# A change to a kernel

A Trainium2 kernel in raw Bass. Each change is traced through the code before it is run; then its result is given, and at the end why.

## The inputs

From the reference program:

~~~python
kernel_name = 'mk_decoder_postln_d1_seqx_r4_4f60dd'
~~~

The reference program's inputs, by name, type and shape:

~~~text
x: float32 [4, 512, 256]
ctx_1024: float32 [4, 512, 256]
L0_attn_q_w: float32 [256, 256]
L0_attn_k_w: float32 [256, 256]
L0_attn_v_w: float32 [256, 256]
L0_attn_b_w: float32 [4, 256]
L0_attn_convq_w: float32 [256, 4]
L0_attn_convk_w: float32 [256, 4]
L0_attn_convv_w: float32 [256, 4]
L0_attn_fir_s: float32 [4, 64, 3]
L0_attn_fir_l: float32 [4, 64, 31]
L0_attn_fir_wd: float32 [4, 64, 64]
L0_attn_g1_w: float32 [512, 316]
L0_attn_g1_b: float32 [512]
L0_attn_g2_w: float32 [20, 512]
L0_attn_g2_b: float32 [20]
L0_attn_value_bias: float32 [4]
L0_attn_log_temp: float32 [4]
L0_attn_floor_logit: float32 [4]
L0_attn_onorm_w: float32 [64]
L0_attn_o_w: float32 [256, 256]
L0_xattn_Wq: float32 [256, 256]
L0_xattn_bq: float32 [256]
L0_xattn_Wk: float32 [256, 256]
L0_xattn_bk: float32 [256]
L0_xattn_Wv: float32 [256, 256]
L0_xattn_bv: float32 [256]
L0_xattn_Wo: float32 [256, 256]
L0_xattn_bo: float32 [256]
L0_ffn_w_gate: int32 [768, 256]
L0_ffn_w_up: int32 [768, 256]
L0_ffn_w_down: int32 [256, 768]
~~~

## The kernel

This version passes the check below. Parts that the changes do not touch are left out, as marked.

~~~python
from contextlib import ExitStack
import numpy as np
import concourse.bass as bass
from concourse import mybir
F32 = mybir.dt.float32
I32 = mybir.dt.int32
F32R = mybir.dt.float32r
ALU = mybir.AluOpType
ACT = mybir.ActivationFunctionType
AX = mybir.AxisListType
P = 128
B, L, D = 4, 512, 256
H, DK = 4, 64
KT = D // P
TT = L // P
BT = B * TT
NJ = L // DK
CONV_K, FIR_S, FIR_L, FIR_W = 4, 3, 31, 64
LEVELS = 6
GH = 2 * D
NG = 5
HID = 768
MF = HID // P
XH, XD = 16, 16
TOPK = 6
PIECE = 8
NPIECE = D // PIECE
TOEP_BUFS = 4
HALF = L // 2
# ... lines 30 to 35 stand in the diff
    c["ident"] = np.eye(P)
    row, col = i[:, None] % DK, i[None, :] % DK
    c["above"] = (row < col)
    c["mask_upper"] = (i[None, :] >= i[:, None])
    c["level0"] = -((row % 2 == 1) & (col == row - 1)).astype(float)
    c["ident2"] = (row == col)
    c["blocks"] = (i[:, None] // DK == i[None, :] // DK)
    lev = np.zeros((P, LEVELS - 1, DK // 2))
    for k in range(1, LEVELS):
        even = i[:DK][(i[:DK] >> k) % 2 == 0]
        lev[:, k - 1, :] = ((row >> k) % 2 == 1) & ((row >> (k + 1)) == (even[None, :] >> (k + 1)))
    c["levels"] = lev.reshape(P, -1)
    heads = np.zeros((P, KT, COLS + 12))
    for m in range(KT):
        heads[i, m, 12 + 2 * m + i // DK] = 1.0
    c["heads"] = heads
    sel = np.zeros((4, B, NJ, 2, 4, B, NJ // 2))
    for par in range(2):
        sel[:, :, par::2, par] = np.eye(4 * B * (NJ // 2)).reshape(4, B, NJ // 2, 4, B, NJ // 2)
    c["select"] = sel
    t = np.arange(HALF)
    f = np.arange(P)
    dft, inv = np.zeros((HALF, 4, P)), np.zeros((P, 4, HALF))
    for par in range(2):
        w = 2 * np.pi * ((2 * f + par)[None, :] * t[:, None] % L) / L
        dft[:, 2 * par], dft[:, 2 * par + 1] = np.cos(w), -np.sin(w)
        inv[:, 2 * par], inv[:, 2 * par + 1] = 2 * np.cos(w).T / L, -2 * np.sin(w).T / L
    dft[:, 1, 0] = (-1.0) ** t
    inv[0, 0], inv[0, 1] = 1.0 / L, (-1.0) ** t / L
    c["dft"] = dft.reshape(2, P, 4 * P).transpose(1, 0, 2).reshape(P, -1)
    c["idft"] = inv.reshape(P, -1)
    z = np.ones((P, 2, XH)); z[0, 0] = 0.0
    c["not_dc"] = z.reshape(P, -1)
    c["is_dc"] = (1.0 - z).reshape(P, -1)
    row = np.zeros((P, P)); row[0, 0] = L
    c["dc_row"] = row
    return {n: np.ascontiguousarray(a.astype(np.float32).reshape(P, -1)) for n, a in c.items()}
LATE_CONST = ("dft", "idft", "not_dc", "is_dc", "dc_row")
class Signal:
    def __init__(self, sem, per_round, base=0):
        self.sem, self.n, self.base = sem, per_round, base
    def at(self, rnd, k):
        return rnd * self.n + (self.base + k)
    def two_before(self, rnd):
        return rnd * self.n + (self.base - self.n)
def carve(arena, sizes, at=0):
    out = {}
    for name, shape in sizes.items():
        n = int(np.prod(shape))
        v = arena[:, at:at + n]
        if len(shape) == 2:
            v = v.rearrange("p (a b) -> p a b", a=shape[0])
        elif len(shape) == 3:
            v = v.rearrange("p (a b c) -> p a b c", a=shape[0], b=shape[1])
        elif len(shape) == 4:
            v = v.rearrange("p (a b c d) -> p a b c d", a=shape[0], b=shape[1], c=shape[2])
        out[name] = v
        at += n
    assert at <= arena.shape[1], (at, arena.shape)
# ... lines 95 to 115 left out
def layer(nc, dr, out):
    ctx = ExitStack()
    with ctx:
        def sb(name, shape, dt=F32):
            return ctx.enter_context(nc.sbuf_tensor(name, shape, dt))
        def signals(stage, names, free, pair=False):
            return {n: Signal(nc.alloc_semaphore(name=f"{n}_{stage}"), k, (k * pair + 1) if n in free else 0)
                    for n, k in names.items()}
        def give_back(*of):
            nc.clear_and_free_semaphores([x.sem for sig in of for x in sig])
        banks = ctx.enter_context(nc.psum_tensor("bank", [P, 8, 512], F32))
        bank = [banks[:, i, :] for i in range(8)]
        def next_at():
            return (nc.sbuf_base + 31) // 32 * 32
        def rounded(name, width, at):
            return nc.alloc_sbuf_tensor_at(name, [P, width], F32R, offset=at)[:, :]
        first_ctx_in = Signal(ctx.enter_context(nc.semaphore("first_ctx_in")), 0)
        first_ceo = Signal(ctx.enter_context(nc.semaphore("first_ceo")), 0)
        v_win_at = next_at()
        v_win = sb("v_win", [P, 2, BT, D])
        short = sb("short", [P, BT, D])
        delta = sb("delta", [P, BT, D])
        arena_at = next_at()
        arena = sb("arena", [P, 30624])
        const_shapes = {n: a.shape[1] for n, a in shape_constants().items() if n not in LATE_CONST}
        const = {n: sb("c_" + n, [P, w]) for n, w in const_shapes.items()}
        ident = const["ident"]
        levels = const["levels"][:, :].rearrange("p (k c) -> p k c", k=LEVELS - 1)
        late = carve(v_win[:, :, :, :].rearrange("p two t c -> p (two t c)"), {
            "dft": (2, 4 * P), "idft": (4, HALF), "xq_w": (KT, D), "xkv_w": (KT, 2 * D), "xo_w": (KT, D),
            "ffn_int": (2, KT * HID)})
        FFN_INT = 2 * 4 * P + 4 * HALF + KT * D + KT * 2 * D + KT * D
        late.update(carve(arena, {"not_dc": (2, XH), "is_dc": (2, XH), "dc_row": (1, P)}, at=30416))
        dft, idft, xq_w, xkv_w, xo_w = (late[n] for n in ("dft", "idft", "xq_w", "xkv_w", "xo_w"))
        not_dc, is_dc, dc_row = (late[n] for n in ("not_dc", "is_dc", "dc_row"))
        qkv_at = next_at()
        qkv_w = sb("qkv_w", [P, KT, 3 * D])
        ffn = [late["ffn_int"][:, 0, :], late["ffn_int"][:, 1, :], qkv_w[:, :, :].rearrange("p k n -> p (k n)")]
        first_ctx, ceo_0 = ffn[2][:, 2 * D:6 * D].rearrange("p (t c) -> p t c", t=TT), ffn[2][:, 0:4 * D]
        ffn_w = [rounded("w_gate", KT * HID, v_win_at + 4 * FFN_INT), rounded("w_up", KT * HID, v_win_at + 4 * (FFN_INT + KT * HID)),
                 rounded("w_down", KT * HID, qkv_at)]
        wg, wu = (w.rearrange("p (k n) -> p k n", k=KT) for w in ffn_w[0:2])
        wd = ffn_w[2].rearrange("p (k n) -> p k n", k=MF)
        stats = sb("stats", [P, BT, NG, 3, H])
        unused = sb("unused", [P, 2, DK])
        def stat_of(b, n, s):
            return stats[:, bass.ds(b * TT, TT), n, s, :]
        ffn_in = Signal(ctx.enter_context(nc.semaphore("ffn_in")), 0)
        ffn_ready = Signal(ctx.enter_context(nc.semaphore("ffn_ready")), 0)
        beta_w = sb("beta_w", [P, KT, COLS])
        conv_w = sb("conv_w", [P, 6, CONV_K])
        short_w = sb("short_w", [P, KT, FIR_S])
        g1x_w = carve(arena, {"g1x_w": (KT, GH)}, at=B * NJ * D)["g1x_w"]
        g1s_w = sb("g1s_w", [P, GH])
        g1_bias = sb("g1_bias", [P, GH // P])
        g2_w = sb("g2_w", [P, GH // P, COLS])
        onorm = sb("onorm", [P, 1])
        ow_w = sb("ow_w", [P, KT, D])
        xq_b = sb("xq_b", [P, D])
        xkv_b = sb("xkv_b", [P, 2 * D])
        xo_b = sb("xo_b", [P, D])
        g2_bias = sb("g2_bias", [P, NG * H])
        gate_par = sb("gate_par", [P, 3, H])
        inv_temp = sb("inv_temp", [P, H])
        inv_temp5 = sb("inv_temp5", [P, H, NG])
        floor = sb("floor", [P, H])
# ... lines 182 to 187 stand in the diff
        loaded = Signal(ctx.enter_context(nc.semaphore("loaded")), 0)
        ready = Signal(ctx.enter_context(nc.semaphore("ready")), 0)
        scratch = sb("scratch", [P, 1])[:]
        n_loads = [0]
        WL = B * NJ * D
        filtered = arena[:, 0:WL].rearrange("p (f t c) -> p f t c", f=2, c=D)
        SHORT, DELTA, PLAIN, WIDE, LONG = range(NG)
        TOEP = 2 * DK * PIECE
        toep = [arena[:, WL + i * TOEP:WL + (i + 1) * TOEP].rearrange("p (f c) -> p f c", c=PIECE) for i in range(TOEP_BUFS)]
        A2 = carve(arena, {
            "xT": (KT, L), "kq": (2, 4, L), "k_tok": (2, TT, D), "v_sc": (TT, D),
            "above": (TT, 2, KT, DK), "cross": (TT, 2, KT, DK), "atT": (TT, 2, KT, P), "X": (TT, 2, KT, DK),
            "XT": (TT, 2, P), "Z": (2, 2, 4, DK // 2), "full": (TT, 2, KT, P),
            "S": (2, KT, P), "ss": (32,), "ks": (16,), "C": (16,), "root": (TT, H), "rn": (2, 2 * TT, H), "th": (16,),
            "v_piece": (2, PIECE, B * NJ), "fir_s": (4, DK)},
            at=WL + TOEP_BUFS * TOEP)
        s2 = signals(2, {
            "xT_in": 16, "proj": 4, "tap_last": 4, "conv": 12, "silu": 4, "squares": 2, "beta_mm": 1, "beta_rows": 1, "beta_rows_out": 1, "ssq_mm": 1, "q_rows": 1, "q_rows_out": 1,
            "k_turned": 2, "k_out": 2, "beta_th": 1, "beta_out": 1, "ss_eps": 1, "norms": 2, "c_steps": 5,
            "k_scaled": 2, "k_back": 2, "kT_out": 2, "gram": 2, "cross_out": 2,
            "attn_mm": 2, "attn_out": 4, "v_scaled": 1, "z_mm": 10, "z_out": 10, "w_mm": 10, "x_out": 24,
            "x_turned": 10, "xt_out": 12, "end_mm": 6, "full_out": 6, "ks_mm": 3, "r_out": 3,
            "u_mm": 4, "u_out": 4, "s_mm": 3, "s_out": 3, "o_mm": 4, "o_out": 4, "squared": 0, "job_red": 0, "rows_sq": 0, "rows_red": 0, "corner": 0,
            "v_copied": 1, "fir_mm": 1, "windows_out": 1, "turn_mm": 1, "fir_out": 1}, ())
        toep_in = [ctx.enter_context(nc.semaphore(f"toep_in{i}")) for i in range(TOEP_BUFS)]
        heads = const["heads"][:, :].rearrange("p (m c) -> p m c", m=KT)
        by_token = lambda x: x.rearrange("p (t c) -> p t c", t=TT)
        def load_keys_xT(sp, b):
            sp.dma_start(A2["xT"], dr["xT"][b].rearrange("(k p) t -> p k t", p=P)).then_inc(s2["xT_in"].sem, 16)
        def load_toep(sp, piece):
            i = piece % TOEP_BUFS
            for f in range(2):
                src = dr[("toep_w", "toep_l")[f]][piece]
                src = bass.AP(src.tensor, src.offset, [[PIECE, P], [1, DK * PIECE]])
                sp.dma_start(toep[i][:, f * DK:(f + 1) * DK, :].rearrange("p f c -> p (f c)"), src).then_inc(toep_in[i], 16)
        at1 = WL + TOEP_BUFS * TOEP + KT * L
        A1 = [carve(arena, {"xT": (KT, L), "acc": (KT, L), "sh": (KT, L), "v_sq": (KT, L), "sh_sq": (KT, L), "rows": (P,)},
                    at=at1 + u * 5248) for u in range(2)]
        vT = [carve(arena, {"vT": (KT, DK + L)}, at=at1 + 2 * 5248 + b * KT * (DK + L))["vT"] for b in range(B)]
        s1 = signals(1, {
            "xT_in0": 16, "xT_in1": 16, "proj": 2, "tap_last": 2, "conv": 6, "silu": 2, "v_turned": 4, "sh_turned": 2,
            "v_out": 4, "sh_out": 2, "sh_conv": 6, "v_squared": 2, "sh_squared": 2, "sums": 1, "rows_out": 1, "rows_turned": 1,
            "sums_out": 1, "pads": 0}, ())
        def tap_one(nc, acc, src, m, j):
            return nc.vector.scalar_tensor_tensor(out=acc[:, j:L], in0=src[:, 0:L - j],
                                                  scalar=conv_w[:, m, CONV_K - 1 - j:CONV_K - j], in1=acc[:, j:L],
                                                  op0=ALU.mult, op1=ALU.add)
        v_bank, sums_bank = (lambda n: bank[n % 3]), bank[3]
        first_kq, key_bank = A2["kq"][:, 0, :, :], (lambda m: bank[m % 3])
        with nc.Block() as block:
            @block.sync
            def _(sp):
                def load_xT(b):
                    sp.dma_start(A1[b % 2]["xT"], dr["xT"][b].rearrange("(k p) t -> p k t", p=P))\
                        .then_inc(s1[f"xT_in{b % 2}"].sem, 16)
                def load(dst, src):
# ... lines 244 to 257 stand in the diff
                load(beta_w[:, :, 0:H], dr["b_wT"].rearrange("(k p) n -> p k n", p=P))
                load(g2_w[:, :, 0:NG * H], dr["g2_wT"].rearrange("(k p) n -> p k n", p=P))
                load(onorm[0:DK, :], dr["onorm"].rearrange("(p a) -> p a", a=1))
                load(onorm[DK:P, :], dr["onorm"].rearrange("(p a) -> p a", a=1))
                load(ow_w[:], dr["o_wT"].rearrange("(k p) n -> p k n", p=P))
                load(xq_b[0:1, :], dr["xq_b"].rearrange("(a n) -> a n", a=1))
                load(xkv_b[0:1, :], dr["xkv_b"].rearrange("(a n) -> a n", a=1))
# ... lines 265 to 273 stand in the diff
            @block.tensor
            def _(pe):
                turned_bank = lambda w: bank[4 + w % 2]
                def project(n):
                    b, m = n // KT, n % KT
                    if m == 0:
                        pe.wait_ge(s1[f"xT_in{b % 2}"].sem, s1[f"xT_in{b % 2}"].at(b // 2, 16))
                    if n >= 3:
                        pe.wait_ge(s1["conv"].sem, 3 * (n - 2))
                    for k in range(KT):
                        i = nc.tensor.matmul(v_bank(n)[:], qkv_w[:, k, (m + 4) * P:(m + 5) * P], A1[b % 2]["xT"][:, k, :],
                                             start=(k == 0), stop=(k == KT - 1))
                    i.then_inc(s1["proj"].sem, 1)
                def turn_v(b):
                    pe.wait_ge(s1["silu"].sem, s1["silu"].at(b, 2))
                    for w in range(4):
                        if b or w >= 2:
                            pe.wait_ge(s1["v_out"].sem, 4 * b + w - 1)
                        for j in range(2):
                            for k in range(KT):
                                c = (2 * w + j) * DK
                                i = nc.tensor.transpose(turned_bank(w)[:, j * D + k * P:j * D + (k + 1) * P],
                                                        vT[b][:, k, c:c + P], ident[:])
                        i.then_inc(s1["v_turned"].sem, 1)
                def turn_short(b):
                    pe.wait_ge(s1["sh_conv"].sem, s1["sh_conv"].at(b, 6))
                    for i2 in range(2):
                        if b:
                            pe.wait_ge(s1["sh_out"].sem, s1["sh_out"].at(b - 1, i2 + 1))
                        for t in range(2):
                            for k in range(KT):
                                i = nc.tensor.transpose(bank[6 + i2][:, t * D + k * P:t * D + (k + 1) * P],
                                                        A1[b % 2]["sh"][:, k, (2 * i2 + t) * P:(2 * i2 + t + 1) * P], ident[:])
                        i.then_inc(s1["sh_turned"].sem, 1)
                def head_sums(b):
                    if b == 0:
                        pe.wait_ge(loaded.sem, 16 * n_loads[0])
                    pe.wait_ge(s1["v_squared"].sem, s1["v_squared"].at(b, 2))
                    pe.wait_ge(s1["sh_squared"].sem, s1["sh_squared"].at(b, 2))
                    if b:
                        pe.wait_ge(s1["sums_out"].sem, s1["sums_out"].at(b - 1, 1))
                    a1 = A1[b % 2]
                    rows = (a1["sh"], a1["sh_sq"], vT[b][:, :, DK:], a1["v_sq"])
                    for j in range(4):
                        for m in range(KT):
                            for t in range(TT):
                                i = nc.tensor.matmul(sums_bank[COLS * t:COLS * (t + 1), 0:P], heads[:, m, 12 - 4 * j:12 - 4 * j + COLS],
                                                     rows[j][:, m, t * P:(t + 1) * P], start=(j == 0 and m == 0),
                                                     stop=(j == 3 and m == KT - 1))
                    i.then_inc(s1["sums"].sem, 1)
                def turn_sums(b):
                    pe.wait_ge(s1["rows_out"].sem, s1["rows_out"].at(b, 1))
                    nc.tensor.transpose(sums_bank[:, P:2 * P], A1[b % 2]["rows"], ident[:]).then_inc(s1["rows_turned"].sem, 1)
# ... lines 327 to 332 stand in the diff
                    for k in range(KT):
# ... lines 334 to 343 stand in the diff
                project(6)
                turn_short(0)
                head_sums(0)
                turn_short(1)
                project(7)
                turn_sums(0)
                head_sums(1)
                turn_v(2)
                turn_sums(1)
                project_keys(0)
                project_keys(1)
                turn_v(3)
                project_keys(2)
                turn_short(2)
                turn_short(3)
                project_keys(3)
# ... lines 360 to 366 stand in the diff
                        if b >= 2:
                            act.wait_ge(s1["silu"].sem, s1["silu"].at(b - 2, 2))
                        a(A1[b % 2]["acc"][:, m, :], v_bank(KT * b + m)[:], ACT.Copy, scale=conv_w[:, m + 4, CONV_K - 1:CONV_K])\
                            .then_inc(s1["tap_last"].sem, 1)
                def silus(b):
                    for m in range(KT):
                        act.wait_ge(s1["conv"].sem, s1["conv"].at(b, 3 * m + 3))
                        a(vT[b][:, m, DK:], A1[b % 2]["acc"][:, m, :], ACT.Silu).then_inc(s1["silu"].sem, 1)
                def v_squares(b):
                    for m in range(KT):
                        act.wait_ge(s1["silu"].sem, s1["silu"].at(b, m + 1))
                        a(A1[b % 2]["v_sq"][:, m, :], vT[b][:, m, DK:], ACT.Square).then_inc(s1["v_squared"].sem, 1)
                def short_squares(b):
                    for m in range(KT):
                        act.wait_ge(s1["sh_conv"].sem, s1["sh_conv"].at(b, 3 * m + 3))
                        a(A1[b % 2]["sh_sq"][:, m, :], A1[b % 2]["sh"][:, m, :], ACT.Square).then_inc(s1["sh_squared"].sem, 1)
                def v_out(b):
                    for w in range(4):
                        act.wait_ge(s1["v_turned"].sem, s1["v_turned"].at(b, w + 1))
                        nc.scalar.copy(v_win[:, :, b * TT + w, :],
                                       bank[4 + w % 2][:].rearrange("p (t c) -> p t c", t=2)).then_inc(s1["v_out"].sem, 1)
                def short_out(b):
                    for i2 in range(2):
                        act.wait_ge(s1["sh_turned"].sem, s1["sh_turned"].at(b, i2 + 1))
                        nc.scalar.copy(short[:, b * TT + 2 * i2:b * TT + 2 * i2 + 2, :],
                                       bank[6 + i2][:].rearrange("p (t c) -> p t c", t=2)).then_inc(s1["sh_out"].sem, 1)
                def rows_out(b):
                    act.wait_ge(s1["sums"].sem, s1["sums"].at(b, 1))
                    nc.scalar.copy(A1[b % 2]["rows"], sums_bank[:, 0:P]).then_inc(s1["rows_out"].sem, 1)
                def sums_out(b):
                    act.wait_ge(s1["rows_turned"].sem, s1["rows_turned"].at(b, 1))
                    nc.scalar.copy(stats[:, b * TT:(b + 1) * TT, SHORT:PLAIN + 1:2, 0:2, :].rearrange("p t n s h -> p t n (s h)"),
                                   by_token(sums_bank[:, P:2 * P])[:, :, 0:16].rearrange("p t (n c) -> p t n c", n=2))\
                        .then_inc(s1["sums_out"].sem, 1)
                def key_tap_last(m):
                    act.wait_ge(s2["proj"].sem, m + 1)
                    if m == 0:
                        act.wait_ge(s1["silu"].sem, s1["silu"].at(2, 2))
                    a(first_kq[:, m, :], key_bank(m)[:], ACT.Copy, scale=conv_w[:, m, CONV_K - 1:CONV_K]).then_inc(s2["tap_last"].sem, 1)
                def key_silu(m):
                    act.wait_ge(s2["conv"].sem, 3 * m + 3)
                    a(first_kq[:, m, :], first_kq[:, m, :], ACT.Silu).then_inc(s2["silu"].sem, 1)
                taps_last(0)
                taps_last(1)
                silus(0)
                v_out(0)
                silus(1)
                taps_last(2)
                v_out(1)
                v_squares(0)
                short_squares(0)
                short_out(0)
                v_squares(1)
                taps_last(3)
                rows_out(0)
                short_squares(1)
                sums_out(0)
                short_out(1)
                silus(2)
                silus(3)
                v_out(2)
                rows_out(1)
                key_tap_last(0)
                sums_out(1)
                key_tap_last(1)
                v_out(3)
                key_tap_last(2)
                short_out(2)
                key_silu(0)
                short_out(3)
                key_tap_last(3)
                key_silu(1)
                key_silu(2)
                key_silu(3)
# ... lines 441 to 447 stand in the diff
                        for j in range(1, CONV_K):
                            if j == 1:
                                dve.wait_ge(s1["tap_last"].sem, s1["tap_last"].at(b, m + 1))
                            else:
                                dve.wait_ge(s1["conv"].sem, s1["conv"].at(b, 3 * m + j - 1))
                            tap_one(nc, A1[b % 2]["acc"][:, m, :], v_bank(KT * b + m), m + 4, j).then_inc(s1["conv"].sem, 1)
                def short_conv(b):
                    dve.wait_ge(s1["silu"].sem, s1["silu"].at(b, 2))
                    if b >= 2:
                        dve.wait_ge(s1["sums"].sem, s1["sums"].at(b - 2, 1))
                    for k in range(KT):
                        for j in range(FIR_S):
                            src = vT[b][:, k, DK - j:DK - j + L]
                            w = short_w[:, k, FIR_S - 1 - j:FIR_S - j]
                            if j == 0:
                                v.tensor_scalar(A1[b % 2]["sh"][:, k, :], src, w, None, ALU.mult).then_inc(s1["sh_conv"].sem, 1)
                                continue
                            dve.wait_ge(s1["sh_conv"].sem, s1["sh_conv"].at(b, FIR_S * k + j))
                            v.scalar_tensor_tensor(out=A1[b % 2]["sh"][:, k, :], in0=src, scalar=w, in1=A1[b % 2]["sh"][:, k, :],
                                                   op0=ALU.mult, op1=ALU.add).then_inc(s1["sh_conv"].sem, 1)
# ... lines 468 to 473 stand in the diff
                    for j in range(1, CONV_K):
                        if j == 1:
                            dve.wait_ge(s2["tap_last"].sem, m + 1)
                        else:
                            dve.wait_ge(s2["conv"].sem, 3 * m + j - 1)
                        tap_one(nc, first_kq[:, m, :], key_bank(m), m, j).then_inc(s2["conv"].sem, 1)
            @block.gpsimd
            def _(pool):
                g = nc.gpsimd
                for b in range(B):
                    g.memset(vT[b][:, 0, 0:DK], 0.0).then_inc(s1["pads"].sem, 1)
                    g.memset(vT[b][:, 1, 0:DK], 0.0).then_inc(s1["pads"].sem, 1)
                g.memset(beta_w[:], 0.0).then_inc(s1["pads"].sem, 1)
                g.memset(g2_w[:], 0.0).then_inc(s1["pads"].sem, 1)
                g.memset(g1s_w[:], 0.0).then_inc(s1["pads"].sem, 1)
                g.memset(xq_b[:], 0.0).then_inc(s1["pads"].sem, 1)
                g.memset(xkv_b[:], 0.0).then_inc(s1["pads"].sem, 1)
                g.memset(half_exp[:, 0, :], -0.5).then_inc(s1["pads"].sem, 1)
                g.memset(half_exp[:, 1, :], 0.5).then_inc(s1["pads"].sem, 1)
        A3 = []
        for u in range(2):
            a3 = carve(arena, {
                "xT": (KT, L), "statT": (L,),
                "hdnT": (GH // P, L), "lgr": (P,), "lg": (TT, H, NG), "mx": (TT, H), "w": (TT, H, NG),
                "sq_b": (1024,), "x": (TT, D), "pv": (TT, D), "ps": (TT, D), "pd": (TT, D), "onT": (KT, L), "ssh": (TT * H,),
                "rh": (TT * H,), "ln": (TT, 6), "mv": (TT, 2), "ve": (TT,), "rs": (TT,), "nm": (TT,)}, at=B * NJ * D + KT * GH + u * 10600)
            a3["pwl"] = a3["hdnT"].rearrange("p k c -> p (k c)").rearrange("p (f t c) -> p f t c", t=TT, f=2)
            a3["on"], a3["xr"] = a3["pv"], a3["ps"]
            A3.append(a3)
        s3 = signals(3, {
            "xT3_in0": 16, "xT3_in1": 16, "x3_in0": 16, "x3_in1": 16, "last_sq": 0, "last_red": 0, "small": 0, "roots": 0, "st_zero": 0,
            "last_root": 0, "st_turned": 1, "st_out": 1, "hdn_mm": 4, "gelu": 4, "lg_mm": 1, "lg_rows": 1, "lg_rows_out": 1,
            "lg_pre": 4, "lg_exp": 1, "lg_post": 5, "p_wl": 3, "p_v": 1, "p_sd": 3, "o_sum": 3, "mix_sq": 2, "mix_ss": 4,
            "r_head": 2, "o_turned": 2, "o_norm": 2, "oT_out": 2, "y_mm": 2, "res": 2, "ln_st": 9, "ln_rs": 1, "nm_out": 1,
            "x1_out": 4}, ())
        def load_turned_rows(sp, b):
            sp.dma_start(A3[b % 2]["xT"], dr["xT"][b].rearrange("(k p) t -> p k t", p=P)).then_inc(s3[f"xT3_in{b % 2}"].sem, 16)
        def load_rows(sp, b):
            sp.dma_start(A3[b % 2]["x"], dr["x"][b].rearrange("(t p) d -> p t d", p=P)).then_inc(s3[f"x3_in{b % 2}"].sem, 16)
        hid_bank = lambda b, m: bank[2 + m % 2] if b else bank[m]
        flat_z = A2["Z"].rearrange("p h a n c -> p (h a n c)")
        A2["R"], A2["U"] = flat_z[:, 0:D], flat_z[:, D:2 * D]
        A2["sq"] = A2["XT"].rearrange("p t e c -> p (t e c)").rearrange("p (k c) -> p k c", k=KT)
        k_sq = A2["above"].rearrange("p t e k c -> p (t e k c)")
        kq_of = lambda b: A2["kq"][:, b % 2, :, :]
        kT_of, qT_of = (lambda b: kq_of(b)[:, 0:KT, :]), (lambda b: kq_of(b)[:, KT:2 * KT, :])
        tok_of = lambda b: A2["k_tok"][:, b % 2, :, :]
        norms_of = lambda b, a: A2["rn"][:, b % 2, a * TT:(a + 1) * TT, :]
        OPENING = 8
        FIRST_OF, LAST_LEVELS = (8, 14, 20, 29, NPIECE), range(25, 29)
        pieces_of = lambda b: range(FIRST_OF[b], LAST_LEVELS[0] if b == B - 2 else FIRST_OF[b + 1])
        fir_bank = lambda n: bank[4 + n % 2 if n < OPENING else 3]
        tok_bank = lambda n: bank[2 + n % 2 if n < OPENING else 3]
        FROM_ROWS = [(SHORT, 2), (PLAIN, 2), (SHORT, 3), (PLAIN, 3)]
        JOBS = [(WIDE, 0), (LONG, 0), (DELTA, 0), (WIDE, 1), (DELTA, 1), (LONG, 1),
                (DELTA, 2), (WIDE, 2), (LONG, 2), (WIDE, 3), (LONG, 3)]
        KS_BANK, S_BANK, O_BANK = 2, 4, 5
        zw_first = (4, 0)
# ... lines 532 to 539 left out
        ident_half = lambda a: ident[half(a), half(a)]
        def branch(n, b):
# ... lines 542 to 544 left out
            return src.rearrange("p t (h c) -> p t h c", h=H)
# ... lines 546 to 551 left out
        def squares_of(j):
# ... lines 553 to 558 left out
            return x.rearrange("p (t h c) -> p t h c", t=TT, h=H) if JOBS[j][0] == DELTA else x.rearrange("p (t c) -> p t c", c=DK)
        def rows_squared(j):
            return delta[:, j * TT:(j + 1) * TT, :].rearrange("p t (h c) -> p t h c", h=H)
# ... lines 562 to 566 left out
        with nc.Block() as block:
            @block.sync
            def _(sp):
# ... lines 570 to 579 left out
                for b in range(B):
# ... lines 581 to 583 left out
                    if b == B - 1:
                        sp.wait_ge(s2["proj"].sem, s2["proj"].at(B - 1, 4))
                        sp.dma_start(first_ctx, dr["ctx"][0].rearrange("(t p) d -> p t d", p=P)).then_inc(first_ctx_in.sem, 16)
# ... lines 587 to 591 left out
                sp.dma_start(g1x_w, dr["g1x_wT"].rearrange("(k p) n -> p k n", p=P)).then_inc(g1x_in.sem, 16)
# ... lines 593 to 595 left out
                for n in ("dft", "idft"):
                    sp.dma_start(late[n].rearrange("p k f -> p (k f)"), dr["c_" + n]).then_inc(late_loaded.sem, 16)
                for n in ("xq_w", "xkv_w", "xo_w"):
                    sp.dma_start(late[n], dr[n + "T"].rearrange("(k p) n -> p k n", p=P)).then_inc(late_loaded.sem, 16)
            @block.tensor
            def _(pe):
# ... lines 602 to 606 left out
                def project(b, m):
# ... lines 608 to 613 left out
                    for k in range(KT):
                        i = mm(proj_bank(m)[:], qkv_w[:, k, m * P:(m + 1) * P], A2["xT"][:, k, :],
                               start=(k == 0), stop=(k == KT - 1))
                    i.then_inc(s2["proj"].sem, 1)
# ... lines 618 to 624 left out
                def turn_beta(b):
                    pe.wait_ge(s2["beta_rows_out"].sem, s2["beta_rows_out"].at(b, 1))
                    nc.tensor.transpose(bank[KS_BANK][:, P:2 * P], A2["R"][:, 0:P], ident[:]).then_inc(s2["beta_mm"].sem, 1)
# ... lines 628 to 654 left out
                def turn_k(b):
# ... lines 656 to 658 left out
                    for i2 in range(2):
                        for t in range(2):
                            for k in range(KT):
                                i = nc.tensor.transpose(turn_bank(i2)[:, t * D + k * P:t * D + (k + 1) * P],
                                                        kT_of(b)[:, k, (2 * i2 + t) * P:(2 * i2 + t + 1) * P], ident[:])
# ... lines 664 to 672 left out
                def turn_norms(b):
                    pe.wait_ge(s2["q_rows_out"].sem, s2["q_rows_out"].at(b, 1))
                    nc.tensor.transpose(turn_bank(0)[:, P:2 * P], A2["R"][:, P:2 * P], ident[:]).then_inc(s2["ssq_mm"].sem, 1)
                def turn_back(b, i2):
# ... lines 677 to 679 left out
                    for k in range(KT):
                        for t in range(2):
                            i = nc.tensor.transpose(bank[i2][:, (2 * k + t) * P:(2 * k + t + 1) * P],
                                                    tok_of(b)[:, 2 * i2 + t, k * P:(k + 1) * P], ident[:])
# ... lines 684 to 737 left out
                def turn_x(b, k, th):
# ... lines 739 to 744 left out
                    for t2 in range(2):
                        for e in range(2):
                            c = (2 * t2 + e) * P
                            i = nc.tensor.transpose(turn_bank(th)[:, c:c + P],
                                                    A2["X"][:, 2 * th + t2, e, :, :].rearrange("p k c -> p (k c)"), ident[:])
# ... lines 750 to 817 left out
                def updates(b, t, more):
# ... lines 819 to 827 left out
                    for h in range(H):
# ... lines 829 to 838 left out
                def outputs(b, t):
# ... lines 840 to 850 left out
                    for h in range(H):
                        for c in (0, DK):
                            i = mm(bank[O_BANK][c:c + DK, col + h * DK:col + (h + 1) * DK],
                                   A2["atT"][:, t, h % 2, h // 2, c:c + DK], A2["U"][:, h * DK:(h + 1) * DK],
                                   start=(t == 0 and h == 0), stop=(h == H - 1), skip_group_check=True)
# ... lines 856 to 932 left out
            def _(act):
                a = nc.scalar.activation
                def square(j):
# ... lines 936 to 938 left out
                    else:
                        act.wait_ge(s2["fir_out"].sem, (k + 1) * (NPIECE // H))
# ... lines 941 to 950 left out
                def tap_last(b, m):
                    act.wait_ge(s2["proj"].sem, s2["proj"].at(b, m + 1))
                    a(kq_of(b)[:, m, :], proj_bank(m)[:], ACT.Copy, scale=conv_w[:, m, CONV_K - 1:CONV_K])\
                        .then_inc(s2["tap_last"].sem, 1)
                def silu(b, m):
                    act.wait_ge(s2["conv"].sem, s2["conv"].at(b, 3 * m + 3))
                    a(kq_of(b)[:, m, :], kq_of(b)[:, m, :], ACT.Silu).then_inc(s2["silu"].sem, 1)
# ... lines 958 to 971 left out
                def beta_tanh(b):
                    act.wait_ge(s2["beta_mm"].sem, s2["beta_mm"].at(b, 1))
                    a(A2["th"].rearrange("p (t h) -> p t h", t=TT), by_token(bank[KS_BANK][:, P:2 * P])[:, :, 0:H], ACT.Tanh, scale=0.5).then_inc(s2["beta_th"].sem, 1)
                def gate_constants():
                    act.wait_ge(loaded.sem, 16 * n_loads[0])
                    a(inv_temp[:], gate_par[:, 1, :], ACT.Exp, scale=-1.0).then_inc(ready.sem, 1)
# ... lines 978 to 1085 left out
            def _(dve):
# ... lines 1087 to 1117 left out
                def q_sums(b):
                    dve.wait_ge(s2["ssq_mm"].sem, s2["ssq_mm"].at(b, 1))
                    v.tensor_scalar(A2["ss"][:, 0:16].rearrange("p (t h) -> p t h", t=TT), by_token(turn_bank(0)[:, P:2 * P])[:, :, 0:H], 1e-6, None,
                                    ALU.add).then_inc(s2["ss_eps"].sem, 1)
                def k_scale(b, i2):
                    dve.wait_ge(s2["norms"].sem, s2["norms"].at(b, 1))
                    kk = tok_of(b)[:, 2 * i2:2 * i2 + 2, :].rearrange("p t (h c) -> p (t h) c", h=H)
# ... lines 1125 to 1157 left out
                def job_rows(j):
# ... lines 1159 to 1161 left out
                    else:
                        dve.wait_ge(s2["fir_out"].sem, (k + 1) * (NPIECE // H))
# ... lines 1164 to 1218 left out
                def output_out(b, t):
# ... lines 1220 to 1226 left out
                    v.tensor_tensor(delta[:, b * TT + t, :].rearrange("p (h c) -> p h c", h=H),
                                    bank[O_BANK][:, col:col + D].rearrange("p (h c) -> p h c", h=H),
# ... lines 1229 to 1295 left out
            def _(pool):
# ... lines 1297 to 1303 left out
                def k_root(b):
                    pool.wait_ge(s2["c_steps"].sem, s2["c_steps"].at(b, 5))
                    g.tensor_tensor(A2["root"].rearrange("p t h -> p (t h)"), A2["C"], half_exp[:, 1, :], ALU.pow)\
                        .then_inc(s2["norms"].sem, 1)
                def q_roots(b):
# ... lines 1309 to 1312 left out
                    g.tensor_tensor(A2["rn"][:, b % 2, :, :].rearrange("p a h -> p (a h)"), A2["ss"],
                                    half_exp[:, :, :].rearrange("p a n -> p (a n)"), ALU.pow).then_inc(s2["norms"].sem, 1)
                def v_scale(b):
# ... lines 1316 to 1318 left out
                    g.tensor_tensor(A2["v_sc"].rearrange("p t (h c) -> p t h c", h=H),
                                    v_win[:, 1, bass.ds(b * TT, TT), :].rearrange("p t (h c) -> p t h c", h=H),
# ... lines 1321 to 1366 left out
        A4 = carve(arena, {"xeo": (2, TT * D), "ctx": (2, TT * D), "ceo": (2, TT * D)})
# ... lines 1368 to 1379 left out
        ctx_of = lambda b: A4["ctx"][:, b % 2, :].rearrange("p (t c) -> p t c", t=TT)
# ... lines 1381 to 1402 left out
        for u, (at, sg_at, h_at, xr_at, y_at, ln_at) in enumerate(((2048, 4608, 9216, 10240, 0, 5632),
                                                                  (6144, 11264, 12288, 17920, 24424, 25448))):
# ... lines 1405 to 1433 left out
        with nc.Block() as block:
            @block.sync
            def _(sp):
                def load_ctx(b):
                    if b >= 3:
                        sp.wait_ge(s4["ceo"].sem, s4["ceo"].at(b - 3, 2))
                    sp.dma_start(ctx_of(b), dr["ctx"][b].rearrange("(t p) d -> p t d", p=P))\
# ... lines 1441 to 1444 left out
                for n in ("not_dc", "is_dc", "dc_row"):
                    sp.dma_start(late[n].rearrange("p k f -> p (k f)"), dr["c_" + n]).then_inc(dc_loaded.sem, 16)
# ... lines 1447 to 1456 left out
                for w, (n, k) in zip(ffn, (("w_gateT", KT), ("w_upT", KT), ("w_downT", MF))):
                    if n == "w_downT":
                        sp.wait_ge(s4["spec_mm"].sem, spectrum(0, "c", 1) + 1)
                    sp.dma_start(w.bitcast(I32).rearrange("p (k n) -> p k n", k=k),
                                 dr[n].rearrange("(k p) n -> p k n", p=P)).then_inc(ffn_in.sem, 16)
# ... lines 1462 to 1468 left out
            def _(pe):
                mm = nc.tensor.matmul
                def statistics(b):
# ... lines 1472 to 1477 left out
                    for t in range(TT):
                        i = nc.tensor.transpose(bank[ST_BANK][0:60, t * P:(t + 1) * P],
                                                of_batch(b)[:, t, :, :, :].rearrange("p r s h -> p (r s h)"), ident[:])
# ... lines 1481 to 1504 left out
                def turn_logits(b):
                    pe.wait_ge(s3["lg_rows_out"].sem, s3["lg_rows_out"].at(b, 1))
                    nc.tensor.transpose(bank[LG_BANK][:, P:2 * P], A3[b % 2]["lgr"], ident[:]).then_inc(s3["lg_mm"].sem, 1)
                def turn_o(b):
# ... lines 1509 to 1511 left out
                    for k in range(KT):
                        for t in range(TT):
                            i = nc.tensor.transpose(turn3_bank(b, k)[:, t * P:(t + 1) * P], A3[b % 2]["on"][:, t, k * P:(k + 1) * P],
                                                    ident[:])
# ... lines 1516 to 1576 left out
                def turn_delays(p):
# ... lines 1578 to 1580 left out
                    for k in range(4):
                        i = mm(bank[TURN4_BANK][:, k * PW:(k + 1) * PW], A4["aeo"][rows_of(p), k * P:(k + 1) * P],
                               ident[rows_of(p), rows_of(p)], start=True, stop=True)
# ... lines 1584 to 1619 left out
                def turn(b):
# ... lines 1621 to 1627 left out
                    for k in range(KT):
                        for t in range(TT):
                            i = nc.tensor.transpose(x2_bank(b, k)[:, t * P:(t + 1) * P], short[:, b * TT + t, k * P:(k + 1) * P], ident[:])
# ... lines 1631 to 1738 left out
            def _(act):
# ... lines 1740 to 1827 left out
                a(A3[0]["sq_b"].rearrange("p (t h c) -> p t h c", t=TT, h=H), branch(DELTA, B - 1), ACT.Square).then_inc(s3["last_sq"].sem, 1)
# ... lines 1829 to 1893 left out
                for n, (b, m) in enumerate(steps):
# ... lines 1895 to 1898 left out
                    nc.scalar.activation(A5[u]["sg"][:, m % 2, :], gate_bank(n)[:], ACT.Silu, scale=1.0 / 127.0)\
# ... lines 1900 to 1909 left out
            def _(dve):
                v = nc.vector
                def gate_factors():
                    dve.wait_ge(loaded.sem, 16 * n_loads[0])
                    dve.wait_ge(ready.sem, 2)
                    v.tensor_copy(inv_temp5[:], over_last(inv_temp[:], NG)).then_inc(ready.sem, 1)
# ... lines 1916 to 1925 left out
                def last_delta():
# ... lines 1927 to 1930 left out
                    v.tensor_reduce(late_of(1), A3[0]["sq_b"].rearrange("p (t h c) -> p t h c", t=TT, h=H), AX.X, ALU.add)\
# ... lines 1932 to 1937 left out
                def softmax_before(b):
# ... lines 1939 to 1941 left out
                    v.tensor_tensor(flat(lg), by_token(bank[LG_BANK][:, P:2 * P])[:, :, 0:NG * H],
# ... lines 1943 to 1965 left out
                by_head = lambda x: x.rearrange("p t (h c) -> p t h c", h=H)
# ... lines 1967 to 2004 left out
                def head_norm(b):
                    u = b % 2
                    for i2 in range(2):
                        dve.wait_ge(s3["r_head"].sem, s3["r_head"].at(b, i2 + 1))
                        v.tensor_tensor(A3[u]["on"][:, 2 * i2:2 * i2 + 2, :].rearrange("p t (h c) -> p (t h) c", h=H),
# ... lines 2010 to 2267 left out
            def _(pool):
                g = nc.gpsimd
                give_back(s2.values())
                half_up = half_exp[:, 1, :].rearrange("p (t h) -> p t h", t=TT)
                def head_roots(b):
                    u = b % 2
                    for i2 in range(2):
                        part = slice(i2 * 8, i2 * 8 + 8)
                        pool.wait_ge(s3["mix_ss"].sem, s3["mix_ss"].at(b, 2 * i2 + 2))
                        g.tensor_tensor(A3[u]["rh"][:, part], A3[u]["ssh"][:, part], half_exp[:, 0, part], ALU.pow)\
                            .then_inc(s3["r_head"].sem, 1)
                def norm_roots(b):
                    u = b % 2
                    pool.wait_ge(s3["ln_st"].sem, s3["ln_st"].at(b, 9))
                    g.tensor_tensor(A3[u]["rs"], A3[u]["ve"], half_exp[:, 0, 0:TT], ALU.pow).then_inc(s3["ln_rs"].sem, 1)
# ... lines 2283 to 2292 left out
                def root(b):
                    pool.wait_ge(s4["ln_st"].sem, s4["ln_st"].at(b, 9))
                    g.tensor_tensor(A4["rs"][:, b, :], A4["ve"][:, b, :], half_exp[:, 0, 0:TT], ALU.pow).then_inc(s4["ln_rs"].sem, 1)
# ... lines 2296 to 2318 left out
                for b in range(B):
                    u = b % 2
                    pool.wait_ge(s5["ln_st"].sem, s5["ln_st"].at(b, 9))
                    nc.gpsimd.tensor_tensor(A5[u]["rs"], A5[u]["ve"], half_exp[:, 0, 0:TT], ALU.pow)\
                        .then_inc(s5["ln_rs"].sem, 1)
def kernel(**inputs):
# ... lines 2325 to 2337 left out
    arrays = {
        "x": a["x"], "xT": np.ascontiguousarray(a["x"].transpose(0, 2, 1)), "ctx": a["ctx_1024"],
        "qkv_wT": np.concatenate([turned(f"L0_attn_{n}_w") for n in "kqv"], axis=1),
        "b_wT": turned("L0_attn_b_w"),
        "conv_w": np.concatenate([a[f"L0_attn_conv{n}_w"] for n in "kqv"], axis=0),
# ... lines 2343 to 2357 left out
    dr = {n: nc.dram_tensor("in_" + n, v.shape, mybir.dt.from_np(v.dtype), kind="ExternalInput").ap()
          for n, v in arrays.items()}
    out = nc.dram_tensor("out_0", (B, L, D), F32, kind="ExternalOutput").ap()
    layer(nc, dr, out)
    r = _run(nc, [{"in_" + n: v for n, v in arrays.items()}], core_ids=[0])
    return r.results[0]["out_0"]
~~~

## The check

Each version is built for the chip and then run in the instruction-level simulator with its race detector on. The run must end, and the outputs must be finite and agree with the reference within bounds. A version can fail by a data race, a semaphore race, a deadlock, NaN or inf, wrong values, a read of memory that it has not written, or a refusal by the build. The simulator fills memory that was never written with NaN and refuses most reads of bytes that still belong to an earlier tile.

## Change 1, to the kernel above

~~~diff
--- before.py
+++ after.py
@@ -30,6 +30,7 @@
 BIG = 3.0e38
 COLS = 32
 PADS = 15
+WARM = 64
 def shape_constants():
     i = np.arange(P)
     c = {}
@@ -182,6 +183,9 @@
         keep = sb("keep", [P, H])
         half_exp = sb("half_exp", [P, 2, 16])
         first_loaded = Signal(ctx.enter_context(nc.semaphore("first_loaded")), 0)
+        v_w_in = Signal(ctx.enter_context(nc.semaphore("v_w_in")), 0)
+        taps_in = Signal(ctx.enter_context(nc.semaphore("taps_in")), 0)
+        kq_w_in = Signal(ctx.enter_context(nc.semaphore("kq_w_in")), 0)
         dc_loaded = Signal(ctx.enter_context(nc.semaphore("dc_loaded")), 0)
         late_loaded = Signal(ctx.enter_context(nc.semaphore("late_loaded")), 0)
         g1x_in = Signal(ctx.enter_context(nc.semaphore("g1x_in")), 0)
@@ -244,14 +248,16 @@
                     sp.dma_start(dst, src).then_inc(loaded.sem, 16)
                     n_loads[0] += 1
                 load_xT(0)
-                sp.dma_start(qkv_w[:], dr["qkv_wT"].rearrange("(k p) n -> p k n", p=P)).then_inc(first_loaded.sem, 16)
-                sp.dma_start(conv_w[:], dr["conv_w"].rearrange("(m p) j -> p m j", p=P)).then_inc(first_loaded.sem, 16)
+                sp.dma_start(conv_w[:], dr["conv_w"].rearrange("(m p) j -> p m j", p=P)).then_inc(taps_in.sem, 16)
+                load_xT(1)
+                sp.dma_start(ident[:], dr["c_ident"]).then_inc(first_loaded.sem, 16)
                 sp.dma_start(short_w[:], dr["fir_s"].rearrange("(k p) j -> p k j", p=P)).then_inc(first_loaded.sem, 16)
-                sp.dma_start(ident[:], dr["c_ident"]).then_inc(first_loaded.sem, 16)
-                load_xT(1)
                 for n in const:
                     if n != "ident":
                         load(const[n][:], dr["c_" + n])
+                sp.wait_ge(s1["proj"].sem, s1["proj"].at(0, 2))
+                load_xT(2)
+                sp.dma_start(qkv_w[:, :, 0:2 * D], dr["qkv_wT"].rearrange("(k p) n -> p k n", p=P)[:, :, 0:2 * D]).then_inc(kq_w_in.sem, 16)
                 sp.wait_ge(s1["pads"].sem, PADS)
                 load(g1s_w[0:60, :], dr["g1s_wT"])
                 load(g1_bias[:], dr["g1_b"])
@@ -265,9 +271,8 @@
                 load(xo_b[:], dr["xo_b"].partition_broadcast(P))
                 load(g2_bias[:], dr["g2_b"].partition_broadcast(P))
                 load(gate_par[:, :, :].rearrange("p a h -> p (a h)"), dr["gate_par"].partition_broadcast(P))
-                for b in range(2, B):
-                    sp.wait_ge(s1["proj"].sem, s1["proj"].at(b - 2, 2))
-                    load_xT(b)
+                sp.wait_ge(s1["proj"].sem, s1["proj"].at(1, 2))
+                load_xT(3)
                 load_keys_xT(sp, 0)
                 for n in range(TOEP_BUFS):
                     load_toep(sp, n)
@@ -327,6 +332,7 @@
                 def project_keys(m):
                     if m == 0:
                         pe.wait_ge(s2["xT_in"].sem, 16)
+                        pe.wait_ge(kq_w_in.sem, 16)
                         pe.wait_ge(s1["conv"].sem, s1["conv"].at(B - 1, 6))
                     elif m == 3:
                         pe.wait_ge(s2["conv"].sem, 3)
@@ -334,10 +340,14 @@
                         i = nc.tensor.matmul(key_bank(m)[:], qkv_w[:, k, m * P:(m + 1) * P], A2["xT"][:, k, :],
                                              start=(k == 0), stop=(k == KT - 1))
                     i.then_inc(s2["proj"].sem, 1)
-                pe.wait_ge(first_loaded.sem, 16 * 4)
-                pe.wait_ge(s1["pads"].sem, PADS)
+                pe.wait_ge(s1["pads"].sem, 2)
+                for _ in range(WARM):
+                    nc.tensor.matmul(bank[7][0:DK, 0:DK], vT[0][:, 0, 0:DK], vT[0][:, 1, 0:DK], start=True, stop=True)
+                pe.wait_ge(v_w_in.sem, 16)
                 for n in range(5):
                     project(n)
+                pe.wait_ge(first_loaded.sem, 16 * 2)
+                pe.wait_ge(s1["pads"].sem, PADS)
                 turn_v(0)
                 project(5)
                 turn_v(1)
@@ -360,7 +370,10 @@
             @block.scalar
             def _(act):
                 a = nc.scalar.activation
-                act.wait_ge(first_loaded.sem, 16 * 4)
+                act.dma_start(qkv_w[:, :, 2 * D:3 * D], dr["qkv_wT"].rearrange("(k p) n -> p k n", p=P)[:, :, 2 * D:3 * D]).then_inc(v_w_in.sem, 16)
+                act.wait_ge(s1["pads"].sem, PADS)
+                a(inv_temp[:], half_exp[:, 0, 0:H], ACT.Silu)
+                act.wait_ge(taps_in.sem, 16)
                 def taps_last(b):
                     for m in range(KT):
                         act.wait_ge(s1["proj"].sem, s1["proj"].at(b, m + 1))
@@ -441,7 +454,7 @@
             @block.vector
             def _(dve):
                 v = nc.vector
-                dve.wait_ge(first_loaded.sem, 16 * 4)
+                dve.wait_ge(taps_in.sem, 16)
                 dve.wait_ge(s1["pads"].sem, PADS)
                 def conv(b):
                     for m in range(KT):
@@ -468,6 +481,8 @@
                 for b in (0, 2):
                     conv(b)
                     conv(b + 1)
+                    if b == 0:
+                        dve.wait_ge(first_loaded.sem, 16 * 2)
                     short_conv(b)
                     short_conv(b + 1)
                 for m in range(4):
~~~

### Trace

1. The diff, in order.
- `WARM = 64` is a build constant.
- Three new semaphores appear: `v_w_in`, `taps_in`, `kq_w_in`.
- Sync queue: `qkv_w` is split. Columns 0:2D load late on `kq_w_in`; columns 2D:3D move to the scalar queue on `v_w_in`. `conv_w` goes to `taps_in`; `ident` and `short_w` stay on `first_loaded`. `load_xT(1)` and `load_xT(2)` move earlier, and `load_xT(3)` has its own wait.
- `project_keys(0)` gains a wait on `kq_w_in`.
- PE prologue: wait `pads` 2, 64 matmuls into `bank[7]`, wait `v_w_in`; `first_loaded` and `pads` waits move behind five projections.
- Scalar: the DMA, a `pads` wait, a Silu into `inv_temp`, then a `taps_in` wait.
- Vector: `taps_in` at the start, `first_loaded` before the first `short_conv`.

2. Who writes each part of `qkv_w` before it is read? `project(n)` reads `qkv_w[:, k, (m + 4) * P:(m + 5) * P]`: m=0 gives 512:640 and m=1 gives 640:768. The scalar DMA writes 2*256:3*256 = 512:768 for both k. PE waits `v_w_in` for 16, the one DMA's full count, before `project(0)`. `project_keys(m)` reads m*128 for m=0..3, that is 0:512, and the sync DMA writes 0:512. PE waits `kq_w_in` 16 at m=0, ahead of m=1..3. The two DMAs write disjoint columns, and block 2 reads columns 0:512 on the same PE after that wait. Every column has its writer and its wait.

3. Are the shared DMA semaphores unambiguous? `first_loaded` receives `ident` and `short_w`, total 32, and both waits ask for 16*2, the final total, so which DMA finishes first does not matter. `taps_in` gets one DMA and is waited at 16. The Trainium skill's DMA page warns that two DMAs in flight on one semaphore can satisfy an intermediate wait; for `xT_in0` that needs checking. `load_xT(0)` brings 16, waited at `at(0,16)` = 16. `load_xT(2)` is issued after `sp.wait_ge(s1["proj"].sem, s1["proj"].at(0, 2))` = 2. `proj` reaches 2 only after `project(1)`, which follows PE's wait for 16. `xT_in1` behaves alike: `load_xT(3)` waits `at(1,2)` = 4, and projections 2 and 3 follow PE's wait. No intermediate value is shared.

4. Do those reloads overwrite live data? `A1[0]["xT"]` is read by projections 0 and 1; `proj` >= 2 covers both. `A1[1]["xT"]` is read by projections 2 and 3; `proj` >= 4 covers both. `load_keys_xT` still comes after that second wait, into the region below `at1`, so it touches neither A1 area.

5. Does the new sync order make a cycle? Sync issues x0, `conv_w`, x1, `ident`, `short_w` and the constants with no wait, then needs `proj` 2. PE needs `pads` 2, which pool gives without waiting, `v_w_in`, issued first on scalar, and `xT_in0`. So `proj` reaches 2. Then `project(3)` needs `conv` 3, and `project(4)` needs `conv` 6 and x2. Vector's `conv(0)` needs `taps_in`, `pads` 15 and `tap_last`. Scalar's `taps_last(0)` needs `pads` 15, `taps_in` and `proj`. x2 is issued at `proj` 2, before sync waits for `pads` or for `proj` 4. `conv(1)` needs `tap_last` of batch 1, which needs projections 2 and 3; those need only x1 and `conv` 3. Only after `conv(1)` does vector wait `first_loaded`, issued long before. `head_sums(0)` waits for every `loaded`; sync issues those after `proj` 2 and `pads`, before its wait for `proj` 4, so no circle forms. For the last trip, `project(6)` needs x3, issued at `proj` 4. `n_loads` still skips only `ident`, so its count does not move.

6. `pads` at 2: which bytes are covered? Pool's first two memsets are `vT[0][:, 0, 0:DK]` and `vT[0][:, 1, 0:DK]`. Increments on one pool queue count completions; the GPSIMD page has an instruction complete when all eight cores are done, and each core takes instructions in turn, so the second completion cannot precede the first. The total is 8 + 7 = 15 = `PADS`. The warm matmuls read exactly those two slices.

7. Are the warm matmuls legal and harmless? The stationary operand is [128,64], the moving [128,64], the output `bank[7][0:64, 0:64]`, fp32, within one bank, with `start=True`. Could another engine be in bank 7? Its first other use in this block is `turn_short`, PE transposes into `bank[6 + i2]`, and scalar reads it after `sh_turned`. The TensorE page states that MATMULs start and complete in program order, so the 64 writes precede the transposes and their increment. The projections use banks 0-2. The pads are not rewritten: `silus` writes from column DK on, and vector only reads them. The values are finite zeros, overwritten before scalar reads that bank.

8. Is PE's delayed `ident` wait late for any reader? The five projections do not use `ident`; `turn_v(0)` is the first transpose and follows the wait for 32 and `pads` 15. `heads` is guarded by `loaded` in `head_sums(0)`.

9. Silu into `inv_temp`: does it read unwritten bytes or leave a bad value? `half_exp[:, 0, 0:H]` is the 14th memset, covered by `pads` 15. Both operands are [P,4] fp32 in SBUF. `inv_temp` later gets `a(inv_temp[:], gate_par[:, 1, :], ACT.Exp, scale=-1.0)` in `gate_constants`, in the second block on the same engine, and vector reads it after `ready` reaches 2. No printed first-block line reads it, so the value is dead. Could the two scalar writes count as unordered? Scalar's own waits on another engine lie between: `silus(0)` waits for `conv`, which vector raises after waiting for `tap_last`, an increment of a scalar instruction later than this Silu on a queue the PSUM page calls strict FIFO.

10. `conv_w` and `short_w` readers: scalar's `taps_last` and vector's `tap_one` read `conv_w` after `taps_in`. `short_conv(0)` reads `short_w` after `first_loaded` 32; later calls follow on the same queue. The first scalar instruction is a plain DMA with no cast, which HWDGE on ACT may issue.

11. Later writes over `qkv_w`: `first_ctx` overlaps flat columns 512:1536, including the first block's V weights. Sync waits for the last key projection in block 2, and PE had waited both weight semaphores and run all V projections before it. SBUF does not grow; three more semaphores add to roughly 120 printed ones, with those of the last stages left out.

12. No fault remains. The riskiest new access is the warm read of the `vT[0]` pads before the full `pads` count, closed by `pe.wait_ge(s1["pads"].sem, 2)` against pool's first two memsets; next is the split key weight load, closed by `pe.wait_ge(kq_w_in.sem, 16)`. The forecast is a pass.

Verdict before the run: it passes the check (chance of passing: 88 in 100).

### Result

The version passed the check.

## Why change 1 passed

A near version failed with a semaphore race:

~~~text
SemaphoreRace: DVE (I-560) waits for semaphore $104 first_loaded >= 32, which can be met by SP (I-58) (incremented it to 16), SP (I-59) (incremented it to 32) and also by SP (I-59) (incremented it to 32), SP (I-70) (incremented it to 48): on hardware the wait may pass after either.
~~~

From that version to this one:

~~~diff
--- before.py
+++ after.py
@@ -186,4 +186,5 @@
         v_w_in = Signal(ctx.enter_context(nc.semaphore("v_w_in")), 0)
         taps_in = Signal(ctx.enter_context(nc.semaphore("taps_in")), 0)
+        kq_w_in = Signal(ctx.enter_context(nc.semaphore("kq_w_in")), 0)
         dc_loaded = Signal(ctx.enter_context(nc.semaphore("dc_loaded")), 0)
         late_loaded = Signal(ctx.enter_context(nc.semaphore("late_loaded")), 0)
@@ -257,5 +258,5 @@
                 sp.wait_ge(s1["proj"].sem, s1["proj"].at(0, 2))
                 load_xT(2)
-                sp.dma_start(qkv_w[:, :, 0:2 * D], dr["qkv_wT"].rearrange("(k p) n -> p k n", p=P)[:, :, 0:2 * D]).then_inc(first_loaded.sem, 16)
+                sp.dma_start(qkv_w[:, :, 0:2 * D], dr["qkv_wT"].rearrange("(k p) n -> p k n", p=P)[:, :, 0:2 * D]).then_inc(kq_w_in.sem, 16)
                 sp.wait_ge(s1["pads"].sem, PADS)
                 load(g1s_w[0:60, :], dr["g1s_wT"])
@@ -332,5 +333,5 @@
                     if m == 0:
                         pe.wait_ge(s2["xT_in"].sem, 16)
-                        pe.wait_ge(first_loaded.sem, 16 * 3)
+                        pe.wait_ge(kq_w_in.sem, 16)
                         pe.wait_ge(s1["conv"].sem, s1["conv"].at(B - 1, 6))
                     elif m == 3:
~~~

The place where this could most easily have broken is the late key-weight load. Sync issues `qkv_w[:, :, 0:2 * D]` after `proj` 2, while vector's `dve.wait_ge(first_loaded.sem, 16 * 2)` stands between `conv(1)` and `short_conv(0)`, and nothing makes sync hold the late load until that wait has passed or until the two early loads have completed.

In the near version the late load also incremented `first_loaded`. Three DMAs then fed it, `ident`, `short_w` and the key weights, so 32 was no longer the total. The message shows it: I-58 and I-59 bring 32, but I-59 and I-70 also figure as the way past the wait. Vector's wait could therefore pass without one of the two early loads, `ident` or `short_w`; that I-58 is `ident` and I-70 the key weights is likely from the order of the lines. On that path `short_conv` could read `short_w` too early, or, if PE's wait for the same 32 passes likewise, a transpose `ident` (not run).

Here `.then_inc(kq_w_in.sem, 16)` gives the late load its own semaphore, and PE waits on it. `first_loaded` stops at 32, so the wait needs both early DMAs in full. The rule comes from the message; the Trainium skill's DMA page supports it: DMAs in flight on one semaphore can fill each other's count.

On a chip. No chip run of this version is shown, and a pass in the simulator leaves that open.

The trace in hindsight. The forecast was right, and step 3 decided it: `first_loaded` receives two DMAs, "total 32, and both waits ask for 16*2, the final total". Step 2 named the separate wait on `kq_w_in`, though it treated it as data cover rather than as what keeps `first_loaded` unambiguous; step 12 ranked that load second, behind the pads. One sentence of step 5 is loose: it has sync issue every `loaded` DMA after `proj` 2 and `pads`, while the constants go out before both, as that step's own opening says. The pass settles for the simulator the doubts of steps 6, 7 and 9: the `pads` wait at 2, the warm matmuls in `bank[7]`, and the early write of `inv_temp`. Steps 9 and 11 leaned partly on left-out lines for the later readers of `inv_temp` and the total of semaphores.

To carry over. When a load is moved later or split, sum every DMA that increments its semaphore and check that each wait asks for the full total, or that the later DMA is issued only after the earlier wait has passed or after the DMAs which that wait counts have completed.
